# A change to a kernel

A Trainium2 kernel in raw Bass. Each change is traced through the code before it is run; then its result is given, and at the end why.

## The inputs

From the reference program:

~~~python
kernel_name = 'mk_gnn_preln_d4_gnn_r8_f8f24a'
~~~

The reference program's inputs, by name, type and shape:

~~~text
x: float32 [6250, 64]
src: int32 [206250]
dst: int32 [206250]
edge_attr_5: float32 [206250, 5]
edge_attr_64: float32 [206250, 64]
edge_weight: float32 [206250]
L0_gnn_W1: float32 [64, 64]
L0_gnn_b1: float32 [64]
L0_gnn_W2: float32 [64, 64]
L0_gnn_b2: float32 [64]
L0_gnn_W3: float32 [64, 64]
L0_gnn_b3: float32 [64]
L1_gnn_W1: float32 [64, 64]
L1_gnn_b1: float32 [64]
L1_gnn_W2: float32 [64, 64]
L1_gnn_b2: float32 [64]
L2_gnn_Wh: float32 [64, 64]
L2_gnn_bh: float32 [64]
L2_gnn_Wm: float32 [64, 64]
L2_gnn_bm: float32 [64]
L2_gnn_We: float32 [192, 64]
L2_gnn_be: float32 [64]
L2_gnn_Wl: float32 [64, 64]
L2_gnn_r1_W1: float32 [64, 64]
L2_gnn_r1_b1: float32 [64]
L2_gnn_r1_W2: float32 [64, 64]
L2_gnn_r1_b2: float32 [64]
L2_gnn_r2_W1: float32 [64, 64]
L2_gnn_r2_b1: float32 [64]
L2_gnn_r2_W2: float32 [64, 64]
L2_gnn_r2_b2: float32 [64]
L2_gnn_r3_W1: float32 [64, 64]
L2_gnn_r3_b1: float32 [64]
L2_gnn_r3_W2: float32 [64, 64]
L2_gnn_r3_b2: float32 [64]
L3_gnn_W_lin: float32 [64, 128]
L3_gnn_b_lin: float32 [128]
L3_gnn_W_edge: float32 [5, 128]
L3_gnn_b_edge: float32 [128]
L3_gnn_att: float32 [1, 2, 128]
L3_gnn_bias: float32 [64]
~~~

## The kernel

This version passes the check below. Parts that the changes do not touch are left out, as marked.

~~~python
from contextlib import ExitStack
import concourse.bass as bass
from concourse import mybir
F32 = mybir.dt.float32
BF16 = mybir.dt.bfloat16
F16 = mybir.dt.float16
I32 = mybir.dt.int32
ALU = mybir.AluOpType
ACT = mybir.ActivationFunctionType
AX = mybir.AxisListType
P = 128
D = 64
N = 6250
E = 206250
NH = -(-N // P)
NP = NH * P
LAST = N - (NH - 1) * P
U = 8
BC = 96
NB = -(-E // (P * BC))
CE = NB * BC
EP = CE * P
EI = CE // (2 * U)
PAIR = 2 * P
TMAX = (E + NH * (PAIR - 1)) // P
TT = -(-TMAX // (4 * U)) * 4 * U
# ... lines 27 to 38 left out
NB5 = 5
HEADS = 2
# ... lines 41 to 48 left out
HW = HEADS * D + HEADS
KA = D + 1 + NB5
# ... lines 51 to 53 left out
assert NG % 8 == 0 and NH <= 1 << HI_BITS and PAIRS * HI_BITS <= 24 and TQ <= 512
PW = HEADS * D + 2 * HEADS
TAIL = HEADS * (NB5 + 1)
# ... lines 57 to 62 left out
W = 8
TRIO = 3 * W
TRIOS = CE // TRIO
BATCHES = CE // W
GROUPS = CE // U
# ... lines 68 to 78 stand in the diff
PARTS = FULL * PART + len(TAILS)
LASTSUB = (NP - FULL * ND) // P
DUOS = FULL // 2
assert LASTSUB == 1 and NH == 2 * NBS - 1
assert NBS == PART * 5 and FULL % 4 == 0 and PARTS % 4 == 0
TR_L2, TR_MEAN, TR_BACK, TR_ATT, TR_TAIL = 4, 5, 6, 7, 8
EV_PQ, EV_ATT, EV_TAIL = 5, 7, 8
class Chain:
    def __init__(self, eng, sem):
        self.eng, self.sem, self.n, self.base = eng, sem, 0, None
    def __call__(self, ins):
        ins.then_inc(self.sem, 1)
        self.n += 1
        self.eng.wait_ge(self.sem, self.n if self.base is None else self.base + self.n)
def build(nc, a, out):
    ctx = ExitStack()
    with ctx:
        def sb(name, shape, dt=F32):
            return ctx.enter_context(nc.sbuf_tensor(name, shape, dt))
        def sem(name):
            return ctx.enter_context(nc.semaphore(name))
# ... lines 100 to 106 left out
        w5_rows = nc.dram_tensor("w5_rows", (HEADS, NB5), F32).ap()
        ident = sb("ident", [P, P])
        ones = sb("ones", [P, P])
        tri = sb("tri", [P, P])
        iota_lo = sb("iota_lo", [P, P])
        iota_hi = sb("iota_hi", [P, NH])
        bcol = sb("bcol", [P, 1])
        not_first = sb("not_first", [P, 1])
        arena = sb("arena", [P, 12 * CE + TT])
        col = lambda n, dt=F32: arena[:, n * CE:(n + 1) * CE].bitcast(dt)
        hi_f = [col(4), col(2)]
        lo_f = [col(5), col(3)]
# ... lines 119 to 164 left out
        pos_r = keep[:, 0:CE].bitcast(I32)
        key_f0 = keep[:, CE:2 * CE]
        lo_r = keep[:, 2 * CE:2 * CE + CE // 2].bitcast(BF16)
        tab_src = keep[:, 0:TX * RD]
        assert TX * RD <= 2 * CE + CE // 2
# ... lines 170 to 176 left out
        dup = sb("dup", [P, 8, TRIO])
        s_upto, s_past = [dup[:, r] for r in range(2)], [dup[:, 2 + r] for r in range(2)]
        upto_base, past_base = dup[:, 4], dup[:, 5]
        past, past_any = dup[:, 6], dup[:, 7]
        dup_i = sb("dup_i", [P, 5, TRIO], I32)
        excess, own, first, elsewhere, trash = [dup_i[:, n] for n in range(5)]
# ... lines 183 to 189 stand in the diff
        h = sb("h", [P, NH, D])
        hs = sb("hs", [P, NH, D])
        acc = sb("acc", [P, NH, D])
        stat = sb("stat", [P, NH])
        stat2 = sb("stat2", [P, NH])
# ... lines 195 to 199 left out
        onehot = sb("onehot", [P, 2, U, P])
        onehot_t = sb("onehot_t", [P, U * P])
        attr_t = sb("attr_t", [KA, U * P])
        pay = sb("pay", [P, 2, U, RW])
        a5 = sb("a5", [P, 2, U, NB5])
# ... lines 205 to 213 stand in the diff
        rows_i = [gat_flat[0:3 * BITS, n * W * P:(n + 1) * W * P].bitcast(I32) for n in range(2)]
        bits = [oh_flat[0:3 * BITS, n * W * P // 2:(n + 1) * W * P // 2].bitcast(F16) for n in range(2)]
        junk = [oh_flat[:, (2 + n) * W * P // 2:(3 + n) * W * P // 2].bitcast(BF16) for n in range(2)]
        tail_t = onehot_t[0:TAIL, :].rearrange("d (q n) -> d q n", q=2)
        halves = lambda t, n: t[n * D:(n + 1) * D]
        out_t = acc[:].rearrange("p h d -> p (h d)")[:, 0:DUOS * ND]
        out_tail = h_wide[:, 0:P]
        dinv_t = [(gat_flat if n < 4 else oh_flat)[:, n % 4 * ND:(n % 4 + 1) * ND] for n in range(DUOS)]
# ... lines 222 to 226 left out
        acc_flat = acc[:].rearrange("p h d -> p (h d)")
        blank = hs_flat[:, 1024:1024 + BLK]
        h_flat = h[:].rearrange("p h d -> p (h d)")
        b_bc = [hs_flat[:, 0:2 * U * P], acc_flat[:, 0:2 * U * P]]
        b_sb = [acc_flat[0:2 * U, 2 * U * P + n * P:2 * U * P + (n + 1) * P] for n in range(2)]
# ... lines 232 to 245 left out
        bank = [same[n // 2][:, n % 2 * 512:(n % 2 + 1) * 512] for n in range(4)]
# ... lines 247 to 249 left out
        CONVS = ["L0_gnn_W1", "L0_gnn_W2", "L0_gnn_W3", "L1_gnn_W1", "L1_gnn_W2"]
        MLPS = ["h", "r1_1", "r1_2", "m", "r2_1", "r2_2", "r3_1", "r3_2"]
# ... lines 252 to 258 left out
        w_ew = sb("w_ew", [KA, HEADS + 2 * D])
        w_ha = sb("w_ha", [D, PW])
        b_ha = sb("b_ha", [P, PW])
        o5, o6 = 2 * HEADS * D, (2 + NB5) * HEADS * D
        att_bc = hs_flat[:, 0:o5].rearrange("p (h t d) -> p h t d", h=HEADS, t=2)
        we5_bc = hs_flat[:, o5:o6].rearrange("p (k h d) -> p k h d", k=NB5, h=HEADS)
        be5_bc = hs_flat[:, o6:o6 + HEADS * D].rearrange("p (h d) -> p h d", h=HEADS)
        w5 = sb("w5", [P, HEADS, NB5])
        c0 = sb("c0", [P, HEADS])
# ... lines 268 to 273 left out
        s_x = sem("s_x")
        s_w = sem("s_w")
        s_passed = sem("s_passed")
        s_fillable = sem("s_fillable")
        s_filled = sem("s_filled")
# ... lines 279 to 291 left out
        v_bits = sem("v_bits")
        v_and = sem("v_and")
        p_same = sem("p_same")
        v_same = sem("v_same")
# ... lines 296 to 305 left out
        d_attr = [sem(f"d_attr{q}") for q in range(2)]
        d_tab = sem("d_tab")
        v_oh = sem("v_oh")
# ... lines 309 to 315 stand in the diff
        n_tr = sem("n_tr")
        n_cp = sem("n_cp")
        n_mm = sem("n_mm")
# ... lines 319 to 323 left out
        v_ones = sem("v_ones")
# ... lines 325 to 344 left out
        v_w5 = sem("v_w5")
        d_w5 = sem("d_w5")
        v_pen = sem("v_pen")
        d_pen = sem("d_pen")
# ... lines 349 to 371 left out
        W_LOADS = 4 * len(CONVS) + 2 * len(MLPS) + 15
        def hold(eng, s, value):
            eng.wait_ge(s, value)
            eng.sem_inc(s_passed, 1)
        def live(i, n):
            return not isinstance(i, int) or 0 <= i * 8 + n < NG
        def eights(eng, body):
            for n in range(-8, 8):
                body(0, n)
            with eng.Fori(1, NG // 8 - 1) as i:
# ... lines 382 to 387 left out
        def buckets(eng, t, i, q, per=2):
            word = eng.value_load(hi_row[t][0:1, bass.ds(i * per + q, 1)], min_val=0, max_val=(1 << 24) - 1)
            return [nc.s_assert_within((word >> (HI_BITS * p)) & ((1 << HI_BITS) - 1), 0, NH - 1,
# ... lines 391 to 399 stand in the diff
        @block.sync
        def _(sp):
            for key, name in ((1, "src"), (0, "dst")):
                sp.dma_start(key_i[key], a[name].rearrange("(p c) -> p c", p=P)).then_inc(s_key, 16)
            sp.wait_ge(s_x0, 1)
            xin = a["x"]
            sp.dma_start(x[:, 0:NH - 1, :], xin[0:(NH - 1) * P, :].rearrange("(h l) d -> l h d", l=P)).then_inc(s_x, 16)
            sp.dma_start(x[0:LAST, NH - 1, :], xin[(NH - 1) * P:N, :]).then_inc(s_x, 16)
            rows_of = [a[name + "_t"] for name in ("src", "dst")]
            def load_rows(i, j, r):
                for b in range(3):
                    at = bass.ds(i * (2 * TRIO * P) + (j * TRIO + b * W) * P, W * P)
                    for n in range(2):
                        sp.dma_start(rows_i[r][b * BITS + n * 16:b * BITS + n * 16 + 13, :],
                                     rows_of[n][:, at].to_broadcast([13, W * P])).then_inc(s_rows[r], 16)
            sp.wait_ge(v_gaps, 1)
            load_rows(0, 0, 0)
# ... lines 417 to 433 stand in the diff
            for k in range(5):
                with sp.Fori(0, FULL // 4) as i:
                    for n in range(4 * PART):
                        sp.wait_ge(e_part, i * (4 * PART) + (k * PARTS + n + 1))
                        s0 = n % (2 * PART) // 2 * PART
                        sp.dma_start(a_ring4[n % 4],
                                     by_dst[:, bass.ds(i * 4 + (n // (2 * PART) * 2 + n % 2), 1), s0:s0 + PART, :].rearrange("p o s x -> p (o s) x"))\
# ... lines 441 to 444 left out
            for q in range(2):
                sp.wait_ge(d_scat[q], EI * 16 * U)
# ... lines 447 to 457 left out
            def load_edges(k, i, n):
                sp.dma_start(pay4[n], rec[:, bass.ds(i * (4 * U) + n * U, U), :]).then_inc(l_pay[n], 16)
                sp.dma_start(lo_bc[n], lo_rows[bass.ds(i * 4 + n, 1), :].to_broadcast([P, U * P])).then_inc(l_lo[n], 16)
# ... lines 461 to 476 left out
            sp.dma_start(nodes_rows(h_table), proj[:, :, 0:HW]).then_inc(d_table, 16)
            sp.dma_start(pen10, pen_row.to_broadcast([P, NG * 10])).then_inc(d_pen, 16)
            def scores(i, n):
# ... lines 480 to 488 left out
                if live(i, n + 2):
# ... lines 490 to 493 left out
                    sp.dma_start(b_bc[n % 2], b_row[n % 4:n % 4 + 1].to_broadcast([P, 2 * U * P])).then_inc(t_bb[n % 2], 16)
# ... lines 495 to 500 left out
        def _(pool):
            nc.gpsimd.memset(ident[:], 0.0).then_inc(s_const, 1)
# ... lines 503 to 512 left out
            nc.gpsimd.iota(trash.rearrange("p (b t) -> p b t", t=W), [[0, 3], [P, W]], base=0, channel_multiplier=1).then_inc(s_const, 1)
            nc.gpsimd.iota(bit_no[:], [[1, 1]], base=0, channel_multiplier=1).then_inc(s_const, 1)
# ... lines 515 to 517 left out
            nc.gpsimd.affine_select(out=ident[:], in_=ident[:], compare_op=ALU.not_equal, fill=1.0,
                                    base=0, pattern=[[-1, P]], channel_multiplier=1).then_inc(s_const, 1)
            nc.gpsimd.affine_select(out=tri[:], in_=ones[:], compare_op=ALU.is_gt, fill=0.0,
                                    base=0, pattern=[[1, P]], channel_multiplier=-1).then_inc(s_const, 1)
            nc.gpsimd.iota(tile_iota, [[1, TT]], base=0, channel_multiplier=0,
                           allow_small_or_imprecise_dtypes=True).then_inc(s_tiles, 1)
            pool.sem_inc(p_put, 12)
            counts = adj.rearrange("c p (x o) -> (c p x) o", o=1)
            def record(q, u):
                nc.gpsimd.indirect_dma_start(
                    rec_src, bass.IndirectOffsetOnAxis(ring_i[:, q, u:u + 1], 0), pay[:, q, u, :], None,
                    bounds_check=SLOTS - 1, oob_is_err=False).then_inc(d_scat[q], 16)
            def group(number, q):
                hold(pool, a_ring, number + 1)
                for u in range(U):
                    record(q, u)
            def batch(i, b):
                if b % 3 == 0:
                    hold(pool, v_put, i * 8 + (b // 3 + 1))
                for t in range(W):
                    c = b % 3 * W + t
                    nc.gpsimd.indirect_dma_start(
                        counts, bass.IndirectOffsetOnAxis(put_at[:, b // 3 % 4, c:c + 1], 0), put_n[:, b // 3 % 4, c:c + 1], None,
# ... lines 541 to 557 stand in the diff
                pool.wait_ge(d_scat[q], EI * 16 * U)
            for k in range(2):
                pool.wait_ge(d_table, 16 * (1 + k))
                with pool.Fori(0, NG // 4) as i:
                    for n in range(4):
                        hold(pool, l_idx, i * 4 + (k * NG + n + 1))
                        for u in range(U):
                            nc.gpsimd.indirect_dma_start(
                                gat4[n][:, u, :], None, q_table[k],
                                bass.IndirectOffsetOnAxis(ring_i[:, n, u:u + 1], 0)).then_inc(l_gat[n], 16)
            pool.wait_ge(d_table, 16 * 3)
            with pool.Fori(0, NG // 8) as i:
                for n in range(8):
                    hold(pool, t_idx, nth(i, n))
                    for u in range(U):
                        nc.gpsimd.indirect_dma_start(
                            gat8[n][:, u, :], None, h_table,
                            bass.IndirectOffsetOnAxis(ring_i[:, n, u:u + 1], 0)).then_inc(t_gat[n], 16)
        @block.scalar
        def _(act):
            def load(dst, src):
                act.dma_start(dst, src).then_inc(s_w, 16)
# ... lines 580 to 616 left out
            act.dma_start(rec_src.rearrange("(p g u) r -> p g (u r)", p=P, u=U),
                          pay[:, 0].rearrange("p u r -> p (u r)").unsqueeze(1).to_broadcast([P, TT // U, U * RW]))\
                .then_inc(s_filled, 16)
# ... lines 620 to 622 left out
            def load_attr(pair, q):
                act.dma_start(attr_in[q][0:D, :], at64[:, bass.ds(pair * (2 * U * P) + q * U * P, U * P)]).then_inc(d_attr[q], 16)
                act.dma_start(attr_in[q][D + 1:KA, :], at5t[:, bass.ds(pair * (2 * U * P) + q * U * P, U * P)]).then_inc(d_attr[q], 16)
                act.dma_start(a5[:, q], at5[:, bass.ds(pair * (2 * U) + q * U, U), :]).then_inc(d_attr[q], 16)
            def fill_record(pair, q, more=True):
                cols = bass.ds(pair * (2 * U) + q * U, U)
                act.copy(ring_i[:, q, :], pos_r[:, cols])
                act.copy(pay[:, q, :, 0], key_f0[:, cols])
                act.copy(pay[:, q, :, 1], lo_r[:, cols])
                act.wait_ge(d_attr[q], pair * 48 + 48)
                act.copy(pay[:, q, :, 2:2 + NB5], a5[:, q])
                for b in range(4):
                    act.wait_ge(p_pre, pair * 8 + (q * 4 + b + 1))
                    last = act.copy(pay[:, q, 2 * b:2 * b + 2, S5:RW],
                                    bank[4 + b % 2][:, 0:2 * (RW - S5)].rearrange("p (c w) -> p c w", c=2))
                    last.then_inc(a_pre, 1)
                act.wait_ge(a_pre, pair * 8 + (q * 4 + 6))
                act.sem_inc(a_ring, 1)
                if more:
                    load_attr(pair + 1, q)
# ... lines 643 to 660 stand in the diff
            def node_copies(tr, ev, dst, rows):
                for c, (_, n) in enumerate(CHUNKS):
                    act.wait_ge(n_tr, NCH * tr + c + 1)
# ... lines 664 to 678 stand in the diff
                act.wait_ge(e_scaled, (k + 1) * (DUOS + 1))
                act.activation(out_tail, out_tail, fn, bias=b_conv[k][0:D, 0:1]).then_inc(a_out, 1)
            act.wait_ge(v_put, TRIOS)
            for n in range(DUOS):
                act.wait_ge(p_dinv, n + 1)
                act.copy(dinv_t[n], bank[n % 2][:]).then_inc(a_dinv, 1)
            act.wait_ge(p_dinv, DUOS + 1)
# ... lines 686 to 694 left out
            act.wait_ge(s_w, 16 * W_LOADS)
# ... lines 696 to 710 left out
            def propagate_act(k):
# ... lines 712 to 723 left out
                def group(i, n, left=4):
                    if left > 2:
                        distance(i + (n + 2) // 4, (n + 2) % 4)
                    if left > 1:
                        onehot_rows(i + (n + 1) // 4, (n + 1) % 4)
                    silu(i, n)
# ... lines 730 to 771 left out
        def _(pe):
            mm = nc.tensor.matmul
            pe.wait_ge(s_const, 11)
            for key in (1,):
                pe.wait_ge(v_l[2 * key], NH)
                mm(bank[0][:, 0:NH], tri[:], cnt[:], start=True, stop=True)
                mm(bank[1][:, 0:NH], ones[:], cnt[:], start=True, stop=True).then_inc(p_base, 1)
                pe.wait_ge(v_base, 1)
                for j in range(4):
                    last = mm(bank[2 + j][0:1, 0:TQ], not_first[0:NH, :], tile_ge[0:NH, j * TQ:(j + 1) * TQ],
                              start=True, stop=True)
                last.then_inc(p_hi, 1)
            def edge_terms(pair, q):
                pe.wait_ge(d_attr[q], pair * 48 + 48)
                for b in range(4):
                    pe.wait_ge(a_pre, pair * 8 + (q * 4 + b + 1))
                    for j in range(2):
# ... lines 789 to 821 stand in the diff
                    if c == 0:
                        pe.wait_ge(v_h, wait_h)
                    if c >= 2:
                        pe.wait_ge(n_cp, NCH * tr + c - 1)
                    for j in range(n):
                        last = nc.tensor.transpose(bank[c % 2][0:width, j * P:(j + 1) * P], src[:, c0_ + j, :], ident[:])
# ... lines 828 to 845 left out
            def spread_dinv():
                for c, (c0_, n) in enumerate(CHUNKS):
                    duo, half = c // 2, c % 2
                    if c >= 4 and half == 0:
                        pe.wait_ge(a_dinv, duo - 1 if duo < DUOS else DUOS)
# ... lines 851 to 856 left out
            def conv(k):
                for duo in range(DUOS):
                    sums = [halves(bank[6 + duo % 2], n) for n in range(2)]
                    seq = k * (DUOS + 1) + duo
                    if seq >= 2:
                        pe.wait_ge(e_scaled, seq - 1 if duo >= 2 else k * (DUOS + 1))
# ... lines 863 to 883 left out
                pe.wait_ge(e_scaled, k * (DUOS + 1) + DUOS - 1)
# ... lines 885 to 891 left out
                mm(sums, hs[:, NH - 1, :], ident[:], start=False, stop=True).then_inc(e_part, 1)
# ... lines 893 to 896 left out
            def project_out(k):
                for c, (_, n) in enumerate(CHUNKS):
                    if c % 2 == 0:
                        pe.wait_ge(a_out, (k - 1) * (DUOS + 1) + c // 2 + 1)
                    if c >= 2:
                        pe.wait_ge(n_ev, NCH * k + c - 1)
                    for j in range(n):
                        last = mm(bank[2 + c % 2][:, j * D:(j + 1) * D], out_chunk(c, j), halves(w_conv[k], c % 2), start=True, stop=True)
                    last.then_inc(n_mm, 1)
            def back(k, tr):
                for c, (_, n) in enumerate(CHUNKS):
                    if c % 2 == 0:
                        pe.wait_ge(a_out, k * (DUOS + 1) + c // 2 + 1)
                    if c >= 2:
                        pe.wait_ge(n_cp, NCH * tr + c - 1)
                    for j in range(n):
                        o = c % 2 * D
                        last = nc.tensor.transpose(bank[c % 2][:, j * D:(j + 1) * D], out_chunk(c, j), ident[o:o + D, o:o + D])
                    last.then_inc(n_tr, 1)
            def same_edges():
                def tile(i, n):
# ... lines 918 to 935 stand in the diff
                    project(k, lambda c, j: hT[:, c % 2, j * P:(j + 1) * P], w_conv[k][0:D, :], D,
                            tr=tr, chunk=transposes(tr, 1 if k == 0 else 2))
                else:
# ... lines 939 to 945 stand in the diff
                if k in (2, 4):
                    back(k, 1 if k == 2 else 3)
            pe.wait_ge(d_tab, 16)
            for b in range(4):
                for j in range(4):
                    m = min(P, TT - (4 * b + j) * P)
                    if m > 0:
                        last = nc.tensor.transpose(bank[2 + b][0:m, j * P:(j + 1) * P],
                                                   tabs[1][:, (4 * b + j) * P:(4 * b + j) * P + m, 1], ident[:])
# ... lines 955 to 1022 left out
            def scores(i, n):
                if live(i, n + 2):
                    pe.wait_ge(t_b, nth(i, n + 2))
                    pe.wait_ge(t_cb, nth(i, n))
                    nc.tensor.transpose(bank[n % 2][0:2 * U, 0:P], b_e[(n + 2) % 4], ident[:]).then_inc(t_bt, 1)
# ... lines 1028 to 1048 left out
        def _(dve):
            v = nc.vector
            do = Chain(dve, v_ch)
            def wide(ap, width):
                return ap.unsqueeze(2).to_broadcast([P, ap.shape[1], width])
            v.memset(blank, 0.0).then_inc(v_blank, 1)
            do(v.memset(w_ew[0:D, 0:HEADS], 0.0))
            v.memset(w_ew[D:KA, :], 0.0).then_inc(v_wz, 1)
# ... lines 1057 to 1063 left out
            v.memset(attr_in[1][D:KA, :], 1.0).then_inc(v_ones, 1)
# ... lines 1065 to 1094 left out
            def rank(key):
# ... lines 1096 to 1130 left out
                for p in range(PAIRS - 2, -1, -1):
                    do(v.scalar_tensor_tensor(word, word, float(1 << HI_BITS), by_group[:, :, 2 * p], ALU.mult, ALU.add))
                do(v.tensor_copy(hi_row[key][:], word))
                do(v.memset(zeros, 0.0))
                do(v.memset(pos_f, float(P * P * TT)))
                steps = Chain(dve, v_l[2 * key + 1])
                with dve.Fori(0, NH) as b:
                    steps.base, steps.n = b * 3, 0
                    steps(v.tensor_scalar(mask, hi_f[key], iota_hi[:, bass.ds(b, 1)], None, ALU.is_equal))
                    steps(v.tensor_tensor_scan(scan, mask, zeros, start[:, bass.ds(b, 1)], ALU.add, ALU.add))
                    dve.sem_inc(s_passed, 1)
                    steps(v.copy_predicated(pos_f, mask, scan))
                do(v.tensor_copy(mask, pos_f))
                do(v.tensor_scalar(scan.bitcast(I32), mask, P - 1, None, ALU.bitwise_and))
                do(v.tensor_scalar(mask, mask, 7, None, ALU.arith_shift_right))
# ... lines 1146 to 1191 stand in the diff
            dve.sem_inc(l_add, OFF * PAIRS)
            dve.sem_inc(l_msg, OFF)
            dve.sem_inc(l_oht, OFF)
            for lagged in (t_idx, t_b, t_bt, t_cb, t_abs, t_rel, t_m, t_ai, t_nt, t_mm, t_s, t_ex, t_w, t_oh, t_out):
# ... lines 1196 to 1206 stand in the diff
                do(v.tensor_tensor(h[:], x[:], wide(stat[:], D), ALU.subtract))
                do(v.tensor_tensor(acc[:], h[:], h[:], ALU.mult))
                do(v.tensor_reduce(stat2[:], acc[:], AX.X, ALU.add))
                v.tensor_scalar(stat2[:], stat2[:], 1.0 / D, LN_EPS, ALU.mult, ALU.add).then_inc(dve_ln, 1)
                dve.wait_ge(act_ln, n + 2)
# ... lines 1212 to 1220 stand in the diff
                    r = k % 2
                    dve.wait_ge(s_rows[r], i * 192 + (k // 2 + 1) * 96)
                    v.tensor_scalar(rows_i[r], rows_i[r], bit_mask[0:3 * BITS, 0:1], None, ALU.bitwise_and).then_inc(v_and, 1)
                    dve.wait_ge(v_and, i * 4 + (k + 1))
                    v.tensor_scalar(bits[r], rows_i[r], bit_scale[0:3 * BITS, 0:1], 1.0, ALU.mult, ALU.subtract).then_inc(v_bits, 1)
                def count(i, k, n):
                    t, r, c = n % W, k % 2, n
                    no = k * TRIO + n
                    seen, out_ = same[no % 2], junk[no % 2]
                    dve.wait_ge(p_same, i * (4 * TRIO) + (no + 1))
                    dve.wait_ge(v_same, i * (4 * TRIO) + (no + 1))
                    last = v.tensor_scalar(out_[:, 0:(t + 1) * P], seen[:, 0:(t + 1) * P], THR, 0.0, ALU.max, ALU.add,
                                           accum_out=s_upto[r][:, c:c + 1])
                    if t < W - 1:
                        last = v.tensor_scalar(out_[:, (t + 1) * P:W * P], seen[:, (t + 1) * P:W * P], THR, 0.0, ALU.max, ALU.add,
                                               accum_out=s_past[r][:, c:c + 1])
                    last.then_inc(v_same, 1)
                def place(i, k):
                    r = k % 2
                    post.base, post.n = i * 36 + k * 9, 0
                    dve.wait_ge(v_same, i * (4 * TRIO) + ((k + 1) * TRIO + 2))
                    post(v.scalar_tensor_tensor(excess, s_upto[r], 64.0, upto_base, ALU.mult, ALU.subtract))
                    post(v.tensor_scalar(own, excess, 7, None, ALU.arith_shift_right))
                    post(v.tensor_scalar(excess, excess, P - 1, None, ALU.bitwise_and))
                    post(v.tensor_tensor(past, s_past[r], past_base, ALU.subtract))
                    post(v.tensor_tensor(past_any, past, excess, ALU.add))
                    post(v.tensor_scalar(first, past_any, 0.0, -1.0, ALU.is_equal, ALU.mult))
                    post(v.tensor_tensor(elsewhere, trash, key_a[:, bass.ds(i * (4 * TRIO) + k * TRIO, TRIO)], ALU.bitwise_xor))
                    post(v.tensor_tensor(elsewhere, elsewhere, first, ALU.bitwise_and))
# ... lines 1250 to 1263 stand in the diff
                    dve.wait_ge(n_mm, NCH * k + c + 1)
                    v.tensor_tensor(hs[:, c0_:c0_ + n, :],
# ... lines 1266 to 1272 stand in the diff
                    dve.wait_ge(e_part, 4 + k * PARTS + (duo + 1) * 2 * PART)
                    v.tensor_tensor(out_t[:, duo * ND:(duo + 1) * ND], bank[6 + duo % 2][:], dinv_t[duo], ALU.mult).then_inc(e_scaled, 1)
                dve.wait_ge(e_part, 4 + (k + 1) * PARTS)
                v.tensor_tensor(out_tail, bank[6][0:D, 0:P], dinv_tail, ALU.mult).then_inc(e_scaled, 1)
                if k in (2, 4):
# ... lines 1278 to 1283 left out
                    norm_relu(1 if k == 2 else 2)
# ... lines 1285 to 1287 left out
            def propagate(k):
# ... lines 1289 to 1304 left out
                def index(i, n):
                    v.tensor_copy(ring_i[:, n, :], tabs[1][:, bass.ds(i * (4 * U) + n * U, U), 0]).then_inc(l_idx, 1)
                def onehot_columns(i, n):
                    dve.wait_ge(l_out, i * 4 + (G + n - 1 + OFF))
                    v.tensor_tensor(onehot[:, n % 2], iota_lo[:].unsqueeze(1).to_broadcast([P, U, P]),
                                    wide(tabs[1][:, bass.ds(i * (4 * U) + n * U, U), 1], P), ALU.is_equal).then_inc(l_oh, 1)
# ... lines 1311 to 1320 left out
                def message(i, n):
                    dve.wait_ge(l_fn, i * 4 + (G + n + 1))
                    v.tensor_tensor(msg[n % 2], msg[n % 2], pay4[n][:, :, L1:RW], ALU.mult).then_inc(l_msg, 1)
# ... lines 1324 to 1331 left out
                def group(i, n, first=False, more=True, last=False):
                    node_part(i, n)
                    if not last:
                        onehot_columns(i + (n + 1) // 4, (n + 1) % 4)
                        edge_part(i + (n + 1) // 4, (n + 1) % 4)
                    message(i, n)
                    if more:
                        index(i + 1, n)
                    if not first:
                        gather_sums(i - 1 if n == 0 else i, (n - 1) % 4)
# ... lines 1342 to 1353 left out
            def residual(j, n, other):
                for c, (c0_, m) in enumerate(CHUNKS):
                    dve.wait_ge(f_act, NCH * j + c + 1)
                    cols = slice(c0_ * P, (c0_ + m) * P)
                    v.tensor_tensor(FT[1][:, cols], FT[1][:, cols], other[:, cols], ALU.add).then_inc(f_res, 1)
            propagate(0)
            v.tensor_tensor(h[:], acc[:], wide(mean_w[:], D), ALU.mult).then_inc(v_h, 1)
            for c, (c0_, n) in enumerate(CHUNKS):
                dve.wait_ge(n_tr, NCH * TR_MEAN + c + 1)
                cols = slice(c0_ * P, (c0_ + n) * P)
                v.tensor_tensor(FT[1][:, cols], FT[1][:, cols], bank[c % 2][0:D, 0:n * P], ALU.add).then_inc(n_cp, 1)
# ... lines 1365 to 1373 left out
            for c, (c0_, n) in enumerate(CHUNKS):
                dve.wait_ge(n_mm, NCH * EV_ATT + c + 1)
                m = min(n, 3)
                last = v.tensor_tensor(proj[:, c0_:c0_ + m, :],
                                       bank[2 + c % 2][:, 0:m * PW].rearrange("p (h d) -> p h d", d=PW),
                                       b_ha[:].unsqueeze(1).to_broadcast([P, m, PW]), ALU.add)
                if n > 3:
                    do(last)
                    last = v.tensor_tensor(proj[:, c0_ + 3, :], bank[4 + c % 2][:, 0:PW], b_ha[:], ALU.add)
# ... lines 1383 to 1387 left out
            dve.wait_ge(d_pen, 32)
# ... lines 1389 to 1392 left out
            def index(i, n):
                v.tensor_copy(ring_i[:, n % 8, :], tabs[1][:, bass.ds(i * (8 * U) + n * U, U), 0]).then_inc(t_idx, 1)
# ... lines 1395 to 1408 left out
            def alpha_leak(i, n):
                v.scalar_tensor_tensor(s_rel, s_tmp, SLOPE, s_tmp, ALU.mult, ALU.max).then_inc(t_step, 1)
# ... lines 1411 to 1413 left out
            def mask_scores(i, n):
# ... lines 1415 to 1417 left out
                v.scalar_tensor_tensor(by_head(masked), far, MASK, by_head(b_bc[n % 2]), ALU.mult, ALU.add).then_inc(t_m, 1)
# ... lines 1419 to 1426 left out
            def max_leak(i, n):
                c = cand[n % 2][:, :, 1:5]
                v.scalar_tensor_tensor(c, c, SLOPE, c, ALU.mult, ALU.max).then_inc(t_step, 1)
# ... lines 1430 to 1442 left out
            def weighted(i, n):
# ... lines 1444 to 1448 left out
                v.tensor_tensor(w[:, :, :, D:LH], rec8[n % 8][:, :, 2:8].unsqueeze(2).to_broadcast([P, U, HEADS, NB5 + 1]),
                                ex.to_broadcast([P, U, HEADS, NB5 + 1]), ALU.mult).then_inc(t_w, 1)
            def onehot_columns(i, n):
                v.tensor_tensor(onehot[:, n % 2], iota_lo[:].unsqueeze(1).to_broadcast([P, U, P]),
                                wide(tabs[1][:, bass.ds(i * (8 * U) + n * U, U), 1], P), ALU.is_equal).then_inc(t_oh, 1)
# ... lines 1454 to 1456 left out
            def bucket_sum(i, n, his, k):
                b, hd = k // HEADS, k % HEADS
# ... lines 1459 to 1462 left out
                v.scalar_tensor_tensor(o, o, score[n % 4][:, c:c + 1], new, ALU.mult, ALU.add).then_inc(t_add, 1)
            def scores(i, n):
# ... lines 1465 to 1476 left out
                else:
                    dve.sem_inc(t_step, 2)
# ... lines 1479 to 1514 left out
                else:
                    dve.sem_inc(t_step, 6)
# ... lines 1517 to 1531 left out
            for hd in range(HEADS):
# ... lines 1533 to 1535 left out
                last = v.tensor_tensor(tails[:, :, hd * (NB5 + 1):(hd + 1) * (NB5 + 1)], parts[:, :, hd, D:LH], wide(r, NB5 + 1), ALU.mult)
# ... lines 1537 to 1545 left out
            v.tensor_tensor(x[:], x[:], bias_bc[:].unsqueeze(1).to_broadcast([P, NH, D]), ALU.add).then_inc(v_h, 1)
# ... lines 1547 to 1574 left out
~~~

## The check

Each version is built for the chip and then run in the instruction-level simulator with its race detector on. The run must end, and the outputs must be finite and agree with the reference within bounds. A version can fail by a data race, a semaphore race, a deadlock, NaN or inf, wrong values, a read of memory that it has not written, or a refusal by the build. The simulator fills memory that was never written with NaN and refuses most reads of bytes that still belong to an earlier tile.

## Change 1, to the kernel above

~~~diff
--- before.py
+++ after.py
@@ -68,11 +68,13 @@
 BITS = 32
 THR = float(BITS - 2)
 LATER = 1.0 / 64
-G_RANK = 40
-G_CONV = G_RANK
-PER_DUO = 6
+PER_DUO = 7
+PUT_LOOPS = TRIOS // 4
+HALF = 8
+H_LOOP = 4 * TRIO // 4
+H_REST = GROUPS - HALF * H_LOOP
 assert CE % (4 * TRIO) == 0 and N <= PAD_NODE < 1 << 13 and PAD_NODE // P >= NH and PAD_NODE // MS == NBS
-assert BATCHES % 24 == 12 and G_RANK % 4 == 0
+assert PUT_LOOPS == 2 * HALF + 1 and 0 <= H_REST < GROUPS
 PART = 5
 FULL = NBD - 1
 TAILS = [(0, 0, 13), (0, 13, 12), (1, 0, 13), (1, 13, 11)]
@@ -183,7 +185,6 @@
         put_at = sb("put_at", [P, 4, TRIO], I32)
         put_n = sb("put_n", [P, 4, TRIO])
         degree = [sb(f"degree{k}", [P, NH]) for k in range(2)]
-        hist_sb = sb("hist_sb", [NH, P])
         dinv = sb("dinv", [P, NH])
         mean_w = sb("mean_w", [P, NH])
         x = sb("x", [P, NH, D])
@@ -205,9 +206,9 @@
         attr_in = [attr_t[:], onehot_t[0:KA, :]]
         gat_flat = gat[:].rearrange("p q u d -> p (q u d)")
         oh_flat = onehot[:].rearrange("p q u l -> p (q u l)")
-        oh16 = onehot[:].rearrange("p q u l -> p (q u l)").bitcast(BF16)
-        bh_hi = oh16[:, 0:2 * U * NH].rearrange("p (q u h) -> p q u h", q=2, u=U)
-        bh_lo = oh16[:, 2 * U * P:4 * U * P].rearrange("p (q u l) -> p q u l", q=2, u=U)
+        hist16 = arena[:, 8 * CE:8 * CE + 512 + U * P].bitcast(BF16)
+        bh_hi = hist16[:, 0:2 * U * NH].rearrange("p (q u h) -> p q u h", q=2, u=U)
+        bh_lo = hist16[:, 1024:1024 + 2 * U * P].rearrange("p (q u l) -> p q u l", q=2, u=U)
         zero_bf = sb("zero_bf", [P, ND // P * D], BF16)
         tile_iota = oh_flat[:, 0:TT]
         hT = h_wide[:].rearrange("d (q n) -> d q n", q=2)
@@ -309,7 +310,6 @@
         p_hist = sem("p_hist")
         p_hist_end = sem("p_hist_end")
         v_hist = sem("v_hist")
-        p_deg = sem("p_deg")
         dve_ln = sem("dve_ln")
         act_ln = sem("act_ln")
         v_h = sem("v_h")
@@ -391,9 +391,9 @@
                                        skip_runtime_bounds_check_because="the chip packed bucket numbers below NH")
                     for p in range(PAIRS)]
         def conv_groups(k, duo):
-            first = G_CONV + PER_DUO * (k * DUOS + duo)
+            first = PER_DUO * (k * DUOS + duo)
             return range(first, min(first + PER_DUO, GROUPS))
-        assert G_CONV + PER_DUO * 5 * DUOS >= GROUPS
+        assert PER_DUO * 5 * DUOS >= GROUPS
         block = ctx.enter_context(nc.Block())
         def nodes_rows(t):
             return t.rearrange("(h l) d -> l h d", l=P)
@@ -417,17 +417,17 @@
             load_rows(0, 1, 1)
             sp.wait_ge(v_pen, 1)
             sp.dma_start(pen_row, pen_sb.rearrange("o g h a -> o (g h a)")).then_inc(d_pen, 16)
-            sp.wait_ge(v_w5, 1)
-            sp.dma_start(w5_rows.rearrange("(o h) f -> o (h f)", o=1), w5[0:1].rearrange("o h f -> o (h f)")).then_inc(d_w5, 16)
-            sp.wait_ge(d_w5, 16)
-            for hd in range(HEADS):
-                sp.dma_start(w_ew[D + 1:KA, hd:hd + 1], w5_rows[hd].rearrange("(f o) -> f o", o=1)).then_inc(d_w5, 16)
             with sp.Fori(1, TRIOS // 2) as i:
                 for r in range(2):
                     hold(sp, v_bits, i * 2 + (r - 1))
                     load_rows(i, r, r)
             sp.wait_ge(v_bits, TRIOS - 1)
             load_rows(TRIOS // 2, 0, 0)
+            sp.wait_ge(v_w5, 1)
+            sp.dma_start(w5_rows.rearrange("(o h) f -> o (h f)", o=1), w5[0:1].rearrange("o h f -> o (h f)")).then_inc(d_w5, 16)
+            sp.wait_ge(d_w5, 16)
+            for hd in range(HEADS):
+                sp.dma_start(w_ew[D + 1:KA, hd:hd + 1], w5_rows[hd].rearrange("(f o) -> f o", o=1)).then_inc(d_w5, 16)
             sp.wait_ge(p_put, BATCHES + 12)
             sp.wait_ge(v_put, TRIOS)
             by_dst = adj[0:NBS * SD].rearrange("(s d) p x -> p d s x", d=SD)
@@ -541,17 +541,14 @@
                         compute_op=ALU.add).then_inc(d_put, 16)
                 pool.wait_ge(d_put, i * (24 * W * 16) + (b + 1) * W * 16)
                 pool.sem_inc(p_put, 1)
-            pool.wait_ge(s_filled, 16)
-            with pool.Fori(0, G_RANK // 2) as i:
-                for q in range(2):
-                    group(i * 2 + q, q)
             pool.wait_ge(s_blank, 16 * (NBS + 1))
             with pool.Fori(0, BATCHES // 24) as i:
                 for b in range(24):
                     batch(i, b)
             for b in range(12):
                 batch(BATCHES // 24, b)
-            with pool.Fori(G_CONV // 2, GROUPS // 2) as i:
+            pool.wait_ge(s_filled, 16)
+            with pool.Fori(0, GROUPS // 2) as i:
                 for q in range(2):
                     group(i * 2 + q, q)
             for q in range(2):
@@ -643,18 +640,13 @@
             def next_record(pair, q, more=True):
                 hold(act, d_scat[q], pair * (16 * U))
                 fill_record(pair, q, more)
-            def fill_by_rank():
+            def fill_start():
                 act.wait_ge(v_pos, 1)
                 act.wait_ge(s_filled, 16)
                 act.wait_ge(v_ones, 1)
                 act.sem_inc(a_pre, 2)
                 for q in range(2):
                     load_attr(0, q)
-                for q in range(2):
-                    fill_record(0, q)
-                with act.Fori(1, G_RANK // 2) as i:
-                    for q in range(2):
-                        next_record(i, q)
             def root(n):
                 act.wait_ge(dve_ln, n + 1)
                 act.activation(stat[:], stat2[:], ACT.Sqrt).then_inc(act_ln, 1)
@@ -664,15 +656,18 @@
                     if c >= 2:
                         act.wait_ge(n_mm, NCH * ev + c - 1)
                     act.copy(dst[0:rows, c % 2, 0:n * P], bank[c % 2][0:rows, 0:n * P]).then_inc(n_cp, 1)
-            fill_by_rank()
             root(0)
             root(1)
             node_copies(0, 0, hT, D)
+            fill_start()
             def outputs(k):
                 fn = ACT.Identity if k in (2, 4) else ACT.Relu
                 for n in range(DUOS):
                     for g in conv_groups(k, n):
-                        next_record(g // 2, g % 2, more=g + 2 < GROUPS)
+                        if g < 2:
+                            fill_record(0, g)
+                        else:
+                            next_record(g // 2, g % 2, more=g + 2 < GROUPS)
                     act.wait_ge(e_scaled, k * (DUOS + 1) + n + 1)
                     cols = out_t[:, n * ND:(n + 1) * ND]
                     act.activation(cols, cols, fn, bias=b_conv[k][:, 0:1]).then_inc(a_out, 1)
@@ -789,33 +784,17 @@
                         at = attr_in[q][:, (2 * b + j) * P:(2 * b + j + 1) * P]
                         last = mm(bank[4 + b % 2][:, j * (RW - S5):(j + 1) * (RW - S5)], at, w_ew[:], start=True, stop=True)
                     last.then_inc(p_pre, 1)
-            def hist_groups(key, i):
-                for q in range(2):
-                    pe.wait_ge(v_oh, i * 2 + (q + 2 * EI * key + 1))
-                    for u in range(U):
-                        last = mm(bank[6][0:NH, 0:P], bh_hi[:, q, u, :], bh_lo[:, q, u, :], start=False, stop=False)
-                    last.then_inc(p_hist, 1)
-            for key in range(2):
-                mm(bank[6][0:NH, 0:P], zero_bf[:, 0:NH], zero_bf[:, 0:P], start=True, stop=False)
-                if key == 0:
-                    with pe.Fori(0, EI) as i:
-                        hist_groups(0, i)
-                else:
-                    pe.wait_ge(v_ones, 1)
-                    pe.wait_ge(d_w5, 48)
-                    each = EI // (G_RANK // 2)
-                    with pe.Fori(0, G_RANK // 2) as i:
-                        for m in range(each):
-                            hist_groups(1, i * each + m)
-                            if m in (1, each - 1):
-                                edge_terms(i, int(m > 1))
-                    for m in range(G_RANK // 2 * each, EI):
-                        hist_groups(1, m)
-                mm(bank[6][0:NH, 0:P], zero_bf[:, 0:NH], zero_bf[:, 0:P], start=False, stop=True)\
-                    .then_inc(p_hist_end, 1)
-                pe.wait_ge(v_hist, key + 1)
-                nc.tensor.transpose(bank[7][:, 0:NH], hist_sb[:], ident[0:NH, 0:NH]).then_inc(p_deg, 1)
-            pe.wait_ge(s_w, 16 * W_LOADS)
+            def hist_group(number, q):
+                pe.wait_ge(v_oh, number + 1)
+                for u in range(U):
+                    last = mm(bank[6][:, 0:NH], bh_lo[:, q, u, :], bh_hi[:, q, u, :], start=False, stop=False)
+                last.then_inc(p_hist, 1)
+            def hist_begin(key):
+                if key:
+                    pe.wait_ge(v_hist, key)
+                mm(bank[6][:, 0:NH], zero_bf[:, 0:P], zero_bf[:, 0:NH], start=True, stop=False)
+            def hist_end(key):
+                mm(bank[6][:, 0:NH], zero_bf[:, 0:P], zero_bf[:, 0:NH], start=False, stop=True).then_inc(p_hist_end, 1)
             def transposes(tr, wait_h, src=h, width=D):
                 def chunk(c):
                     c0_, n = CHUNKS[c]
@@ -918,18 +897,30 @@
                     trio, t = n // TRIO, n % W
                     rows = bits[trio % 2][n % TRIO // W * BITS:(n % TRIO // W + 1) * BITS]
                     if n % TRIO == 0:
-                        pe.wait_ge(v_bits, i * 8 + (trio + 1))
-                    pe.wait_ge(v_same, i * (8 * TRIO) + (n + 1))
+                        pe.wait_ge(v_bits, i * 4 + (trio + 1))
+                    pe.wait_ge(v_same, i * (4 * TRIO) + (n + 1))
                     for half in range(2):
                         mm(bank[2 * (n % 2) + half], rows[:, t * P:(t + 1) * P], rows[:, half * 512:(half + 1) * 512],
                            start=True, stop=half != t // 4)
                     mm(same[n % 2][:, t * P:(t + 1) * P], ident16[:], later16[:], start=False, stop=True).then_inc(p_same, 1)
-                with pe.Fori(0, BATCHES // 24) as i:
-                    for n in range(8 * TRIO):
+                def stretch(i, first):
+                    for n in range(4 * TRIO):
                         tile(i, n)
-                for n in range(4 * TRIO):
-                    tile(BATCHES // 24, n)
+                        if n % 4 == 3 and first is not None:
+                            hist_group(i * H_LOOP + (first + n // 4), n // 4 % 2)
+                return stretch
             pe.sem_inc(e_part, 4)
+            stretch = same_edges()
+            hist_begin(0)
+            with pe.Fori(0, HALF) as i:
+                stretch(i, 0)
+            for n in range(H_REST):
+                hist_group(GROUPS - H_REST + n, n % 2)
+            hist_end(0)
+            hist_begin(1)
+            for n in range(H_REST):
+                hist_group(GROUPS + n, n % 2)
+            pe.wait_ge(s_w, 16 * W_LOADS)
             for k in range(5):
                 if k in (0, 3):
                     tr = 0 if k == 0 else 2
@@ -939,7 +930,12 @@
                     project_out(k)
                 pe.wait_ge(n_ev, NCH * (k + 1))
                 if k == 0:
-                    same_edges()
+                    with pe.Fori(HALF, 2 * HALF) as i:
+                        stretch(i, GROUPS + H_REST - HALF * H_LOOP)
+                    hist_end(1)
+                    stretch(2 * HALF, None)
+                    pe.wait_ge(v_ones, 1)
+                    pe.wait_ge(d_w5, 48)
                     pe.wait_ge(v_same, CE + 2)
                     spread_dinv()
                 conv(k)
@@ -1146,46 +1142,17 @@
                 v.scalar_tensor_tensor(pos_r, scan.bitcast(I32), float(TT), mask, ALU.mult, ALU.add)\
                     .then_inc(v_pos, 1)
             rank(1)
-            def histogram(key):
-                base = 2 * EI * key
-                def group(i, q):
-                    cols = bass.ds(i * (2 * U) + q * U, U)
-                    v.tensor_tensor(bh_hi[:, q], iota_hi[:].unsqueeze(1).to_broadcast([P, U, NH]),
-                                    wide(hi_f[key][:, cols], NH), ALU.is_equal)
-                    v.tensor_tensor(bh_lo[:, q], iota_lo[:].unsqueeze(1).to_broadcast([P, U, P]),
-                                    wide(lo_f[key][:, cols], P), ALU.is_equal).then_inc(v_oh, 1)
-                for q in range(2):
-                    if base:
-                        dve.wait_ge(p_hist, base + q - 1)
-                    group(0, q)
-                with dve.Fori(1, EI) as i:
-                    for q in range(2):
-                        dve.wait_ge(p_hist, i * 2 + (base + q - 1))
-                        group(i, q)
+            def hist_group(key, column, number, q):
+                dve.wait_ge(p_hist, number + 1)
+                cols = bass.ds(column, U)
+                v.tensor_tensor(bh_hi[:, q], iota_hi[:].unsqueeze(1).to_broadcast([P, U, NH]),
+                                wide(hi_f[key][:, cols], NH), ALU.is_equal)
+                v.tensor_tensor(bh_lo[:, q], iota_lo[:].unsqueeze(1).to_broadcast([P, U, P]),
+                                wide(lo_f[key][:, cols], P), ALU.is_equal).then_inc(v_oh, 1)
+            def hist_end(key):
                 dve.wait_ge(p_hist_end, key + 1)
-                v.tensor_copy(hist_sb[:], bank[6][0:NH, 0:P]).then_inc(v_hist, 1)
-                dve.wait_ge(p_deg, key + 1)
-                do(v.tensor_copy(degree[key][:], bank[7][:, 0:NH]))
-            dve.wait_ge(s_w, 16 * W_LOADS)
-            for part in range(2):
-                o = HEADS * D + (1 - part) * HEADS
-                for rows, tile in ((D, w_ha), (P, b_ha)):
-                    both = acc_flat[0:rows, 0:HEADS * D].rearrange("p (h d) -> p h d", h=HEADS)
-                    do(v.tensor_tensor(both, tile[:, 0:HEADS * D].rearrange("p (h d) -> p h d", h=HEADS),
-                                       att_bc[0:rows, :, part, :], ALU.mult))
-                    do(v.tensor_reduce(tile[:, o:o + HEADS], both, AX.X, ALU.add))
-            both = acc_flat[:, 0:HEADS * D].rearrange("p (h d) -> p h d", h=HEADS)
-            do(v.tensor_tensor(both, be5_bc, att_bc[:, :, 1, :], ALU.mult))
-            do(v.tensor_reduce(c0[:], both, AX.X, ALU.add))
-            aj = b_ha[:, HEADS * D:HW]
-            do(v.tensor_tensor(aj, aj, c0[:], ALU.add))
-            for f in range(NB5):
-                do(v.tensor_tensor(both, we5_bc[:, f], att_bc[:, :, 1, :], ALU.mult))
-                do(v.tensor_reduce(w5[:, :, f], both, AX.X, ALU.add))
-                if f == NB5 - 1:
-                    dve.sem_inc(v_w5, 1)
-            histogram(0)
-            histogram(1)
+                do(v.tensor_copy(degree[key][:], bank[6][:, 0:NH]))
+                dve.sem_inc(v_hist, 1)
             dve.sem_inc(l_mm, OFF)
             dve.sem_inc(l_z, OFF)
             dve.sem_inc(l_out, OFF)
@@ -1196,11 +1163,6 @@
                 dve.sem_inc(lagged, LAG)
             dve.sem_inc(t_add, LAG * 8)
             dve.sem_inc(d_bst, LAG * 16)
-            v.tensor_scalar(stat2[:], degree[0][:], 1.0, None, ALU.add).then_inc(dve_ln, 1)
-            do(v.tensor_scalar(mean_w[:], degree[1][:], 1.0, None, ALU.max))
-            do(v.reciprocal(mean_w[:], mean_w[:]))
-            dve.wait_ge(act_ln, 1)
-            do(v.reciprocal(dinv[:], stat[:]))
             def norm_relu(n):
                 do(v.tensor_reduce(stat[:], x[:], AX.X, ALU.add))
                 do(v.tensor_scalar(stat[:], stat[:], 1.0 / D, None, ALU.mult))
@@ -1212,9 +1174,6 @@
                 do(v.reciprocal(stat2[:], stat[:]))
                 do(v.tensor_tensor(h[:], h[:], wide(stat2[:], D), ALU.mult))
                 v.tensor_scalar(h[:], h[:], 0.0, None, ALU.max).then_inc(v_h, 1)
-            dve.wait_ge(s_x, 32)
-            dve.wait_ge(d_pen, 16)
-            norm_relu(0)
             def same_edges():
                 post = Chain(dve, v_post)
                 def prepare(i, k):
@@ -1250,14 +1209,51 @@
                     dve.wait_ge(p_put, i * 12 + (k + 1) * 3)
                     post(v.tensor_copy(put_n[:, k], own))
                     v.tensor_tensor(put_at[:, k], elsewhere, trash, ALU.bitwise_xor).then_inc(v_put, 1)
-                dve.sem_inc(v_same, 2)
-                prepare(0, 0)
-                with dve.Fori(0, TRIOS // 4) as i:
+                def stretch(i, key=None, first=0):
                     for k in range(4):
                         prepare(i, k + 1)
                         for n in range(TRIO):
                             count(i, k, n)
+                            m = (k * TRIO + n) // 4
+                            if n % 4 == 3 and key is not None:
+                                hist_group(key, i * (H_LOOP * U) + (first + m) * U, i * H_LOOP + (key * GROUPS + first + m), m % 2)
                         place(i, k)
+                prepare(0, 0)
+                return stretch
+            dve.sem_inc(v_same, 2)
+            dve.sem_inc(p_hist, 2)
+            stretch = same_edges()
+            with dve.Fori(0, HALF) as i:
+                stretch(i, 0)
+            for n in range(H_REST):
+                hist_group(0, (GROUPS - H_REST + n) * U, GROUPS - H_REST + n, n % 2)
+            hist_end(0)
+            for n in range(H_REST):
+                hist_group(1, n * U, GROUPS + n, n % 2)
+            v.tensor_scalar(stat2[:], degree[0][:], 1.0, None, ALU.add).then_inc(dve_ln, 1)
+            dve.wait_ge(s_w, 16 * W_LOADS)
+            for part in range(2):
+                o = HEADS * D + (1 - part) * HEADS
+                for rows, tile in ((D, w_ha), (P, b_ha)):
+                    both = acc_flat[0:rows, 0:HEADS * D].rearrange("p (h d) -> p h d", h=HEADS)
+                    do(v.tensor_tensor(both, tile[:, 0:HEADS * D].rearrange("p (h d) -> p h d", h=HEADS),
+                                       att_bc[0:rows, :, part, :], ALU.mult))
+                    do(v.tensor_reduce(tile[:, o:o + HEADS], both, AX.X, ALU.add))
+            both = acc_flat[:, 0:HEADS * D].rearrange("p (h d) -> p h d", h=HEADS)
+            do(v.tensor_tensor(both, be5_bc, att_bc[:, :, 1, :], ALU.mult))
+            do(v.tensor_reduce(c0[:], both, AX.X, ALU.add))
+            aj = b_ha[:, HEADS * D:HW]
+            do(v.tensor_tensor(aj, aj, c0[:], ALU.add))
+            for f in range(NB5):
+                do(v.tensor_tensor(both, we5_bc[:, f], att_bc[:, :, 1, :], ALU.mult))
+                do(v.tensor_reduce(w5[:, :, f], both, AX.X, ALU.add))
+                if f == NB5 - 1:
+                    dve.sem_inc(v_w5, 1)
+            dve.wait_ge(act_ln, 1)
+            do(v.reciprocal(dinv[:], stat[:]))
+            dve.wait_ge(s_x, 32)
+            dve.wait_ge(d_pen, 16)
+            norm_relu(0)
             dve.wait_ge(s_blank, 16 * (NBS + 1))
             for k in range(5):
                 for c, (c0_, n) in enumerate(CHUNKS):
@@ -1266,7 +1262,12 @@
                                     bank[2 + c % 2][:, 0:n * D].rearrange("p (h d) -> p h d", d=D),
                                     wide(dinv[:, c0_:c0_ + n], D), ALU.mult).then_inc(n_ev, 1)
                 if k == 0:
-                    same_edges()
+                    with dve.Fori(HALF, 2 * HALF) as i:
+                        stretch(i, 1, H_REST - HALF * H_LOOP)
+                    hist_end(1)
+                    do(v.tensor_scalar(mean_w[:], degree[1][:], 1.0, None, ALU.max))
+                    do(v.reciprocal(mean_w[:], mean_w[:]))
+                    stretch(2 * HALF)
                 if k == 0:
                     dve.wait_ge(a_dinv, DUOS + 1)
                 for duo in range(DUOS):
~~~

### Trace

1. Hunks in order.
- Constants: PER_DUO 7, PUT_LOOPS, HALF, H_LOOP, H_REST; G_RANK and G_CONV go.
- `hist_sb` goes.
- `bh_hi`/`bh_lo` leave `onehot` for `arena` at 8*CE.
- Semaphore `p_deg` goes.
- `conv_groups` starts at 0.
- SP: the w5 block moves behind the row loads.
- Pool: all 204 record groups come after the batches.
- ACT: `fill_start` only loads; the first two groups are filled in `outputs`.
- PE: histograms into bank 6 as [P, NH], interleaved with `tile`.
- DVE: the same interleave; the attention preparation, `norm_relu(0)` and `mean_w` move.

2. Constants. NB = 17, CE = 1632, EI = 102, GROUPS = 204, TRIOS = 68, so PUT_LOOPS = 17 = 2*8+1. H_LOOP = 24, H_REST = 204-192 = 12. NP = 6272; with ND = 512 (out_t against a 512-wide bank), FULL = 12 and DUOS = 6. PER_DUO*5*DUOS = 210, at least 204. The last range, k = 4 and duo = 5, starts at 203 and holds one group. Both asserts hold.

3. Histogram numbering on PE. First half: `i * H_LOOP + (0 + n // 4)` gives 0..23 at i=0, 96..119 at i=4 and 168..191 at i=7. The rest gives 192..203, then key 1 gives 204..215. Second half: `first` = 204+12-192 = 24, so i=8 gives 216 and i=15 ends at 360+24+23 = 407. Every starting number is even, so q alternates with it.

4. DVE side. Key 1 passes first = 12-192 = -180. At i=8 the column is 1536-1440 = 96 = 12*8, number 192+24 = 216. At i=15, m=23 the column is 2880-1256 = 1624, ending at 1632. The key 0 rest covers columns 1536..1631. Both keys cover all columns once, and numbers agree with PE.

5. Can the new waits lock up? `dve.sem_inc(p_hist, 2)` precedes `p_hist >= number+1`. Number 0 needs 1, number 1 needs 2, number 2 needs 3, that is, PE's group 0. PE group 0 follows tile 3 and waits `v_oh >= 1`, which DVE gives after count 3, which needs `p_same >= 4` from tile 3. PE tile 4 needs `v_same >= 5`; 2+4 is present. Count 4 needs tile 4, which follows PE group 0. The cycle never closes, nor does it at i=4: count 387 precedes number 96, and tile 387 precedes PE's wait for 97.

6. Does the mixed increment of `p_hist` race? PE increments only after `v_oh >= 1`, issued by DVE behind the seed of 2. The waits for 1 and 2 are met by the seed, and later ones need PE's ordered stream. The two-slot reuse is exact: the value number+1 means group number-2 has completed.

7. Key changeover. PE `hist_end(0)` raises `p_hist_end`. DVE waits for 1, copies bank 6 to `degree[0]` through `do`, then does `sem_inc(v_hist, 1)`. PE `hist_begin(1)` waits `v_hist >= 1` before writing bank 6. DVE number 204 needs 205, met by PE 202; number 206 needs 207, met by PE 204, after `hist_begin`. No lock and no bank collision.

8. Accumulation in bank 6 stays open over matmuls with start=True in banks 0..3, and for key 1 over the first node transposes and projection. The Trainium skill's PSUM page limits what a first matmul clears to its own 2 KiB bank and the written quadrants. Printed transposes use `bank[c % 2]` and evacuation reads `bank[2 + c % 2]`; `edge_terms` (banks 4, 5) starts later. Bank 6 is untouched.

9. Orientation and operands. lhsT `bh_lo` [128,128] and rhs `bh_hi` [128,49] give [lo, hi], which is `degree`'s [P, NH], so no transpose is needed. zero_bf is 256 wide, and 128 and 49 are read. All are bf16 into fp32 PSUM.

10. Banks 0..3 between the halves. DVE has finished all 768 counts before `norm_relu(0)` raises v_h, on which the first transpose waits. Before tile 768 (v_same target 769, already 770), PE waits `n_ev >= NCH`, whose evacuations follow the projections and so the ACT copies. Thus `v_same`'s early credit is harmless. Its v_bits target is 33, provided by `prepare(7, 4)`.

11. Last stretch, i=16. PE has tiles 1536..1631. DVE `prepare(16, 4)` waits s_rows[0] for 16*192+288 = 3360 = 35*96. SP supplies 1+33+1 = 35 loads, the last after v_bits 67, which `prepare(16, 2)` gives. That load stands before the moved `sp.wait_ge(v_w5, 1)`, so nothing waits in a circle. v_w5 is raised between the halves.

12. w_ew: SP reaches d_w5 = 48; PE waits `v_ones` and `d_w5 >= 48` after its last stretch and before `conv(0)`, the first place where edge terms can run. DVE's stretch does not use d_w5. SP waits v_pen ahead of its loop; the increment of v_pen is in left-out lines and was not moved by a printed hunk.

13. Pool. s_blank comes first, then 204 batches. DVE's `place` waits p_put i*12+(k+1)*3, with 12 credits seeded, and Pool needs only v_put. Record groups then need a_ring from ACT. ACT group 0: a_pre seed 2, target for its end 6 = 2+4. `next_record` for pair 1 waits d_scat 128, exactly the eight scatters of pair 0. Each q reaches 102*128. `more` gives attributes through group 203. How PE places its seven groups in a duo is left out.

14. ACT. `root(0)` waits dve_ln 1, now raised after degree[0]; `root(1)` follows; node copies precede `fill_start`. No DVE wait before v_h needs the records. `fill_start` still waits s_filled before pay is changed. ACT writes `dinv_t` over gat/onehot only after v_put TRIOS, past all bit reads.

15. mean_w now follows `hist_end(1)`, which waits p_hist_end 2, and is first used after `propagate(0)`. Conv's first write of bank 6 comes after PE's `v_same >= CE + 2`, which is reached only in `stretch(2 * HALF)`, behind DVE's degree[1] copy. Read-then-overwrite is ordered.

16. Moved scratch. `hist16` is 512+1024 = 1536 fp32 columns at 8*CE, below CE = 1632; bh_hi takes 784 of the first 1024 halfwords, bh_lo ends at 3072. It no longer meets `bits` and `junk`, which fill onehot. Key 1's hi_f/lo_f (columns 2 and 3) must now live into the second half; SP's a_ring4 loads wait v_put 68, beyond the final histogram. Who owns arena column 8, and where `keep`, `key_a` and `h_wide` lie, is left out; no printed line shows an overlap.

17. Attention preparation uses acc and hs before `norm_relu(0)` and before the first hs write; it waits s_w first. The blank source begins at hs column 1024 and s_blank is waited before hs is overwritten.

18. Weighing: numbering, credits, bank 6 lifetime and moved waits all agree. The riskiest new access is the key 1 accumulation held open over the projection, closed at its end by `hist_end(1)`. The residual risk is arena column 8 in unseen lines. The forecast is a pass.

Verdict before the run: it passes the check (chance of passing: 77 in 100).

### Result

The version passed the check. It also gave the right result on a Trainium2 chip.

## Why change 1 passed

A near version deadlocked:

~~~text
DeadlockException: Deadlock detected!
simulate(): machine quiescent with 16 timeline(s) still parked — deadlock:
  Core 0: DVE waits for SP, SP waits for DVE.
  The program has branches, so an instruction said to be still to come may never run.
  Core 0: DVE is stuck at I-22630 (TensorScalarPtr, kernel.py:1182): s_rows0 (Sem124) is 96 and must be >= 192. SP I-92 (DMACopy, kernel.py:413) would add 16, but comes 8 instructions after I-73, where SP is stuck; 11 more instructions would add to it.
  Core 0: SP is stuck at I-73 
~~~

From that version to this one:

~~~diff
--- before.py
+++ after.py
@@ -418,9 +418,4 @@
             sp.wait_ge(v_pen, 1)
             sp.dma_start(pen_row, pen_sb.rearrange("o g h a -> o (g h a)")).then_inc(d_pen, 16)
-            sp.wait_ge(v_w5, 1)
-            sp.dma_start(w5_rows.rearrange("(o h) f -> o (h f)", o=1), w5[0:1].rearrange("o h f -> o (h f)")).then_inc(d_w5, 16)
-            sp.wait_ge(d_w5, 16)
-            for hd in range(HEADS):
-                sp.dma_start(w_ew[D + 1:KA, hd:hd + 1], w5_rows[hd].rearrange("(f o) -> f o", o=1)).then_inc(d_w5, 16)
             with sp.Fori(1, TRIOS // 2) as i:
                 for r in range(2):
@@ -429,4 +424,9 @@
             sp.wait_ge(v_bits, TRIOS - 1)
             load_rows(TRIOS // 2, 0, 0)
+            sp.wait_ge(v_w5, 1)
+            sp.dma_start(w5_rows.rearrange("(o h) f -> o (h f)", o=1), w5[0:1].rearrange("o h f -> o (h f)")).then_inc(d_w5, 16)
+            sp.wait_ge(d_w5, 16)
+            for hd in range(HEADS):
+                sp.dma_start(w_ew[D + 1:KA, hd:hd + 1], w5_rows[hd].rearrange("(f o) -> f o", o=1)).then_inc(d_w5, 16)
             sp.wait_ge(p_put, BATCHES + 12)
             sp.wait_ge(v_put, TRIOS)
~~~

The easiest break was the moved attention preparation. In the new DVE order `dve.sem_inc(v_w5, 1)` comes only after the eight trips of `with dve.Fori(0, HALF) as i: stretch(i, 0)`. Those trips need bit rows that SP loads.

Before its loop the only row loads that SP runs are `load_rows(0, 0, 0)` and `load_rows(0, 1, 1)`. Each is six DMAs of 16, so `s_rows[0]` reaches 96. `prepare(0, 2)`, inside the first `stretch`, waits for 0*192 + (2 // 2 + 1)*96 = 192, which only SP's `Fori(1, TRIOS // 2)` can supply.

The near version kept `sp.wait_ge(v_w5, 1)` ahead of that loop. Its message shows DVE at a TensorScalarPtr with `s_rows0` 96, needing 192, and the next increment 8 instructions beyond SP's stuck I-73. The text breaks off before naming SP's semaphore, but it says that SP waits for DVE. The repair moves only this block, and of its two waits only `v_w5` is raised by DVE.

In this version the wait stands after `load_rows(TRIOS // 2, 0, 0)`. Once past the earlier waits, `v_gaps` and `v_pen` among them, SP's row loads then need only `v_bits`, which DVE's own prepares raise, and PE asks for `d_w5` 48 only after its last stretch. In the kernel before the change, DVE raised `v_w5` before any `prepare`, which protected the early wait. The deciding rule comes from the code: SP issues in program order, so a wait must not precede loads on which its own increment depends.

The trace in hindsight. The forecast was right. Step 11 decided it: it counts 1+33+1 = 35 loads on `s_rows[0]`, target 3360, and notes that the last load stands before `sp.wait_ge(v_w5, 1)`. It does not work out the cycle that the old position would make. Steps 12, 13 and 16 left open where `v_pen` is raised, where `edge_terms` runs inside `conv`, and who owns arena column 8. The pass, in the simulator and on the chip, settles these for this version: no lock from the first two and no harmful overlap at column 8.

To carry over. When a producer's increment is moved behind a long stretch, find each wait on it and check that the waiting engine does not first owe that stretch its data, starting with the first trip's semaphore target.
